# A change to a kernel

A Trainium2 kernel in raw Bass. Each change is traced through the code before it is run; then its result is given, and at the end why.

## The inputs

The reference program's inputs, by name, type and shape:

~~~text
x: float32 [16, 64, 512]
ctx_1024: float32 [16, 1601, 512]
L0_xattn_Wq1: float32 [512, 512]
L0_xattn_Wk1: float32 [512, 512]
L0_xattn_Wv1: float32 [512, 512]
L0_xattn_Wq2: float32 [512, 512]
L0_xattn_Wk2: float32 [512, 512]
L0_xattn_Wv2: float32 [512, 512]
L0_xattn_fc1_w: float32 [512, 512]
L0_xattn_fc1_b: float32 [512]
L0_xattn_fc2_w: float32 [512, 512]
L0_xattn_fc2_b: float32 [512]
L0_xattn_ln1_g: float32 [512]
L0_xattn_ln1_b: float32 [512]
L0_xattn_ln2_g: float32 [512]
L0_xattn_ln2_b: float32 [512]
L0_xattn_ln3_g: float32 [512]
L0_xattn_ln3_b: float32 [512]
L0_attn_W_in: float32 [1536, 512]
L0_attn_conv_w: float32 [768, 4]
L0_attn_conv_b: float32 [768]
L0_attn_W_gates: float32 [1536, 768]
L0_attn_b_gates: float32 [1536]
L0_attn_forget_base: float32 [768]
L0_attn_W_out: float32 [512, 768]
L0_ffn_gate_w: float32 [8, 512]
L0_ffn_gate_proj_w: float32 [8, 1024, 512]
L0_ffn_up_proj_w: float32 [8, 1024, 512]
L0_ffn_down_proj_w: float32 [8, 512, 1024]
~~~

## The kernel

This version passes the check below. Parts that the changes do not touch are left out, as marked.

~~~python
from contextlib import ExitStack
import concourse.bass as bass
from concourse import mybir
from concourse.alu_op_type import AluOpType as ALU
ACT = mybir.ActivationFunctionType
AX_X = mybir.AxisListType.X
F32 = mybir.dt.float32
U32 = mybir.dt.uint32
F32R = mybir.dt.float32r
I16 = mybir.dt.int16
P = 128
B, S, D = 16, 64, 512
T = B * S
NT = T // P
DC = D // P
# ... lines 16 to 21 left out
HC = HID // P
NE, TOPK, FF = 8, 2, 1024
FC = FF // P
CAP = int(1.25 * T / NE)
SLOTS = TOPK * CAP
# ... lines 27 to 29 left out
TRASH = NE * SLOTS
EPS = 1e-5
SCALE = float((D // 16) ** -0.5)
NEG = -1e38
FLOOR = -5e37
PIECES = ((0, 512, 512), (512, KA - 512, KH * P - 512))
ATANH_TERMS = 9
def dense_groups():
    g = [("m1", c) for c in range(DC)]
# ... lines 39 to 51 stand in the diff
    g += [("t2", i) for i in second] + [("f2", i) for i in first]
    g += [("f1", c, 1) for c in range(DC)] + [("f2", i) for i in second]
    g += [("t4", i) for i in first]
# ... lines 55 to 62 stand in the diff
def weight_units():
# ... lines 64 to 73 stand in the diff
        def sb(name, shape, dt=F32):
            return ctx.enter_context(nc.sbuf_tensor(name, shape, dt))
        def sem(name):
            return ctx.enter_context(nc.semaphore(name))
        ps = ctx.enter_context(nc.psum_tensor("ps", [P, 8, 512], F32))
        group_at = {name: (g % 8, g // 8) for g, name in enumerate(dense_groups())}
        filled = [sem(f"filled{k}") for k in range(8)]
        evacuated = [sem(f"evacuated{k}") for k in range(8)]
        def bank(*g):
            return ps[:, group_at[g][0], :]
        def wait_bank_free(pe, *g):
            k, use = group_at[g]
            if use:
                pe.wait_ge(evacuated[k], use)
        def wait_filled(eng, *g):
            eng.wait_ge(filled[group_at[g][0]], group_at[g][1] + 1)
        def wait_evacuated(eng, *g):
            eng.wait_ge(evacuated[group_at[g][0]], group_at[g][1] + 1)
        def signals_filled(ins, *g):
            ins.then_inc(filled[group_at[g][0]], 1)
        def signals_evacuated(ins, *g):
            ins.then_inc(evacuated[group_at[g][0]], 1)
        units = weight_units()
        unit_at = {name: u for u, name in enumerate(units)}
# ... lines 98 to 105 left out
        big = sb("big", [P, BIG])
        xr = sb("xr", [P, NT, D])
        hr_base = -(-nc.sbuf_base // 32) * 32
        hr = sb("hr", [P, NT, D])
        ident = sb("ident", [P, P])
# ... lines 111 to 116 left out
        lnw = sb("lnw", [P, 7, D])
# ... lines 118 to 134 left out
        lac = sb("lac", [P, 8, HC])
# ... lines 136 to 149 left out
        def at(off, *shape):
            n = 1
            for x in shape:
                n *= x
            assert off + n <= BIG, (off, shape)
            v = big[:, off:off + n]
            if len(shape) == 2:
                v = v.rearrange("p (a b) -> p a b", b=shape[1])
            return v
# ... lines 159 to 162 left out
            assert off + n <= BIG, (off, shape)
            return nc.alloc_sbuf_tensor_at(name, [P, *shape], F32R, offset=base + 4 * off)
        def rounded_hr(name, tile):
            return nc.alloc_sbuf_tensor_at(name, [P, D], F32R, offset=hr_base + 4 * tile * D)
# ... lines 167 to 177 stand in the diff
        cT = [at(o, DC, SK) for o in (23812, 17408)]
        es, kpad = at(30216, KA + 1), at(31050, KA + 1)
        pts, osb = at(31884, KH + 1, P), at(32780, D)
        oT = [rounded("oT_high", 13312, DC, T), rounded("oT_low", 33296, DC, T)]
        uraw = [at(17408 + r * HID, HID) for r in range(4)]
        usplit = [[rounded(f"u{r}{part}", 20480 + 4 * HID * part + r * HID, HID) for part in range(2)] for r in range(4)]
        fbias, spread = rounded("fbias", 37392, D), rounded("spread", 37904, P)
        hsT = [[rounded(f"hT{h}{part}", 4096 * part + 2048 * h, DC, 512) for part in range(2)] for h in range(2)]
        f1T = [rounded(f"f1T{part}", 26624 + 2048 * part, DC, 512) for part in range(2)]
        f1raw = [at(30720 + j * 512, 512) for j in range(2)]
        xhc, gel, alp, bet = (at(o, HC, 512) for o in (8192, 26624, 29696, 32768))
        xcT = [rounded(f"xcT{part}", 11264 + 3072 * part, HC, 512) for part in range(2)]
        sgi = [at(35840 + j * 512, 512) for j in range(2)]
# ... lines 191 to 201 left out
        hid = [at(26240 + j * SLOTS, SLOTS) for j in range(2)]
# ... lines 203 to 205 left out
        yg = [at(33920 + j * 2 * D, TOPK, D) for j in range(4)]
        ytail = at(38016, D)
        ye = [at(j * NS * D, NS, D) for j in range(2)]
        xe = [hflat[:, j * NS * D:(j + 1) * NS * D].rearrange("p (s d) -> p s d", d=D) for j in range(2)]
        xs = nc.dram_tensor("xs", (TRASH + TOPK * T, D), F32, kind="Internal").ap()
        ys = nc.dram_tensor("ys", (TRASH, D), F32, kind="Internal").ap()
        x_in = [sem(f"x_in{j}") for j in range(4)]
        consts_in, lnw_in, wq1_in, wq2_in, wv1_in = map(sem, ("consts_in", "lnw_in", "wq1_in", "wq2_in", "wv1_in"))
        u_in = [sem(f"u_in{r}") for r in range(4)]
        u_high, u_low, u_rows = map(sem, ("u_high", "u_low", "u_rows"))
        t_high, f1_high, f1_low, xc_first, xc_high, xc_low, xr_biased, fb_high, fb_low = map(
            sem, ("t_high", "f1_high", "f1_low", "xc_first", "xc_high", "xc_low", "xr_biased", "fb_high", "fb_low"))
# ... lines 218 to 224 stand in the diff
        pad_cleared, e_done, cnt_done, misc_done, misc_read = map(
            sem, ("pad_cleared", "e_done", "cnt_done", "misc_done", "misc_read"))
        len_step, shifted, bias_done, exp_done = map(sem, ("len_step", "shifted", "bias_done", "exp_done"))
        st_step, gap_done, factor_done, norm_done = map(sem, ("st_step", "gap_done", "factor_done", "norm_done"))
        pt_done = [sem(f"pt_done{s}") for s in range(2)]
        pt_evac = [sem(f"pt_evac{s}") for s in range(2)]
        pv_done, o_copied, o_done, o_high, o_evac = map(sem, ("pv_done", "o_copied", "o_done", "o_high", "o_evac"))
        conv_step, lac_step, lac_done = map(sem, ("conv_step", "lac_step", "lac_done"))
        alpha_done, square_done, alpha_reset, beta_done = map(sem, ("alpha_done", "square_done", "alpha_reset", "beta_done"))
        rec_step, gated, g_high, g_low = map(sem, ("rec_step", "gated", "g_high", "g_low"))
        rt_shift, rt_exp, rt_step, oh_done, idx_done = map(sem, ("rt_shift", "rt_exp", "rt_step", "oh_done", "idx_done"))
        scattered = sem("scattered")
        w_in = [sem(f"w_in{j}") for j in range(RING)]
        xe_in = [sem(f"xe_in{j}") for j in range(2)]
        w_high, w_low, xt_done, xt_high, xt_low = map(sem, ("w_high", "w_low", "xt_done", "xt_high", "xt_low"))
        gu_done, silu_done, hid_done, hid_high, hid_low, down_done, tail_high, y_evac = map(
            sem, ("gu_done", "silu_done", "hid_done", "hid_high", "hid_low", "down_done", "tail_high", "y_evac"))
        y_out = [sem(f"y_out{j}") for j in range(2)]
        y_all = sem("y_all")
        yg_in = [sem(f"yg_in{j}") for j in range(4)]
        mix_step, out_ready, out_done = map(sem, ("mix_step", "out_ready", "out_done"))
# ... lines 246 to 256 left out
        def _(sp):
            def load(dst, src, signal):
                sp.dma_start(dst, src).then_inc(signal, 16)
# ... lines 260 to 267 left out
            for t, name in ((ident[:], "ident"), (own, "own"), (cmask, "cmask"), (kidx_self, "kidx_self"),
                            (sel, "sel"), (tri[:], "tri"), (ones[:], "ones"), (convw[:], "convw"), (fc1b[:], "fc1b"),
# ... lines 270 to 273 left out
            weights(wv1, a["wv1"], wv1_in)
            weights(wq2T, a["wq2T"], wq2_in)
            weights(wk2T, a["wk2T"], wq2_in)
            load(lnw[:], a["lnw"].partition_broadcast(P), lnw_in)
            def load_context(n):
                j = n % 2
                load(nat[j][:, 0:KT, :], a["ctx"][n, 0:KT * P, :].rearrange("(p k) d -> p k d", k=KT), nat_in[j])
                load(nat[j][0:TAIL, KT, :], a["ctx"][n, KT * P:SK, :], nat_in[j])
            def load_columns(n):
                load(cT[n % 2], a["ctxT"][n].rearrange("p (c k) -> p c k", c=DC), ct_in[n % 2])
# ... lines 284 to 294 stand in the diff
                sp.wait_ge(e_done, n + 1)
                load_columns(n + 2)
                sp.wait_ge(pv_done, n + 1)
                load_context(n + 2)
            sp.wait_ge(e_done, B)
            for u, (name, k, *h) in enumerate(units):
                if u >= 4:
                    sp.wait_ge(u_low, u - 3)
                wide = name in ("fg", "ig")
                rows = a["gate_units" if wide else "dense_units"]
                at_unit = {"z2": 0, "f1": DC, "f2": 2 * DC, "xh": 3 * DC, "ga": 3 * DC + HC, "wo": 3 * DC + 2 * HC,
                           "fg": 0, "ig": HC}[name] + k
                load(uraw[u % 4] if wide else uraw[u % 4][:, 0:D], rows[at_unit], u_in[u % 4])
            def load_unit(n, f, first=False):
                if not first:
                    sp.wait_ge(w_low, n * FC + (f - RING + 1))
# ... lines 311 to 316 left out
            wait_filled(sp, "ga", HC - 1, 1)
            for f in range(2):
                load_unit(0, f, first=True)
            sp.wait_ge(rec_step, 3 * (2 * HC - 1) + 2)
            for f in range(2, RING):
                load_unit(0, f, first=True)
            for i in range(NT):
                wait_filled(sp, "wo", i)
            sp.wait_ge(scattered, 16 * NT * TOPK)
# ... lines 326 to 329 left out
            def expert_loads(n, j, last=False):
                for f in range(FC):
                    load_unit(n, f)
                    if f == 0 and not last:
                        sp.wait_ge(xt_done, n * NS)
# ... lines 335 to 340 left out
            for i in range(NT):
                sp.wait_ge(out_ready, i + 1)
                sp.dma_start(out_rows[:, i, :], xr[:, i, :]).then_inc(out_done, 16)
            sp.wait_ge(out_done, 16 * NT)
        @block.tensor
        def _(pe):
            def product(g, cols, pairs):
                wait_bank_free(pe, *g)
                for k, (lhsT, rhs) in enumerate(pairs):
                    mm = nc.tensor.matmul(bank(*g)[:, 0:cols], lhsT, rhs, start=(k == 0), stop=(k == len(pairs) - 1))
                signals_filled(mm, *g)
            def transpose_rows(g, rows):
                wait_bank_free(pe, *g)
                for c in range(DC):
                    mm = nc.tensor.transpose(bank(*g)[:, c * P:(c + 1) * P], rows[:, c * P:(c + 1) * P], ident[:])
                signals_filled(mm, *g)
# ... lines 357 to 364 left out
            for i in range(NT):
                pe.wait_ge(ln_norm[0], i + 1)
                transpose_rows(("t0", i), hr[:, i, :])
            for c in range(DC):
                wait_evacuated(pe, "m1", c)
            for h in range(2):
                for i in range(4 * h, 4 * h + 4):
                    wait_evacuated(pe, "t0", i)
                for c in range(DC):
                    product(("gt", c, h), 512, [(m1[:, d, tok(c)], hT[:, d, half(h)]) for d in range(DC)])
            for h in range(2):
                for c in range(DC):
                    wait_evacuated(pe, "gt", c, h)
                wait_bank_free(pe, "e", h)
                for q in range(4):
                    for d in range(DC):
                        mm = nc.tensor.matmul(bank("e", h)[:, q * P:(q + 1) * P], gT[:, d, tok(4 * h + q)],
# ... lines 382 to 409 stand in the diff
                    product(("q", c, h), 512, [(m2[:, d, tok(c)], hT[:, d, half(h)]) for d in range(DC)])
            for h in range(2):
                for c in range(DC):
                    wait_evacuated(pe, "q", c, h)
# ... lines 414 to 479 left out
            def columns(name, c, h, x):
                u, chunks = unit_at[name, c, h], len(x[0])
                pe.wait_ge(u_low, u + 1)
                wait_bank_free(pe, name, c, h)
                for k in range(chunks):
                    mm = three_terms(bank(name, c, h), [w[:, tok(k)] for w in usplit[u % 4]], [part[k] for part in x],
                                     k == 0, k == chunks - 1)
                signals_filled(mm, name, c, h)
            def chunks_of(parts, n):
                return [[part[:, k, :] for k in range(n)] for part in parts]
# ... lines 490 to 503 left out
            def split_transposes(name, h):
                for i in range(4 * h, 4 * h + 4):
                    if name == "t2":
                        pe.wait_ge(ln_norm[2], i + 1)
                    else:
                        pe.wait_ge(ln_norm[4], i + 1)
                    transpose_rows((name, i), hr[:, i, :])
            def wait_split(name, h):
                for i in range(4 * h, 4 * h + 4):
                    wait_evacuated(pe, name, i)
# ... lines 514 to 517 left out
            def fc2_half(h):
                pe.wait_ge(fb_low, 2)
                for k in range(DC):
# ... lines 521 to 523 left out
                    for q in range(4):
                        g = ("f2", 4 * h + q)
                        if k == 0:
                            wait_bank_free(pe, *g)
                            nc.tensor.matmul(bank(*g), spread[:], fbias[:], start=True, stop=False)
                        mm = three_terms(bank(*g), [part[:, k, tok(q)] for part in f1T],
                                         [w[:, 0:D] for w in usplit[u % 4]], False, k == DC - 1)
                        if k == DC - 1:
                            signals_filled(mm, *g)
                    if k < DC - 1:
                        mm.then_inc(u_rows, 1)
            split_transposes("t2", 0)
            fc1_half(0)
            split_transposes("t2", 1)
# ... lines 538 to 561 stand in the diff
                    pe.wait_ge(g_low, HC * h + k + 1)
                    for q in range(4):
                        g = ("wo", 4 * h + q)
                        if k == 0:
                            wait_bank_free(pe, *g)
                        mm = three_terms(bank(*g), [part[h][k][:, tok(q)] for part in (gated_high, gated_low)],
                                         [w[:, 0:D] for w in usplit[u % 4]], k == 0, k == HC - 1)
                        if k == HC - 1:
# ... lines 570 to 575 stand in the diff
            wait_bank_free(pe, "lg")
            for i in range(NT):
                wait_evacuated(pe, "t5", i)
                for d in range(DC):
                    mm = nc.tensor.matmul(bank("lg")[:, i * NE:(i + 1) * NE], hT5[:, d, tok(i)], gwT[:, d, :],
                                          start=(d == 0), stop=(d == DC - 1))
            signals_filled(mm, "lg")
# ... lines 583 to 585 left out
            for i in range(NT):
                for k in range(i + 1):
                    mm = nc.tensor.matmul(bank("rk")[:, i * W:(i + 1) * W], (tri if k == i else ones)[:],
                                          oh[:, TOPK * k:TOPK * k + TOPK, :].rearrange("p k e -> p (k e)"),
                                          start=(k == 0), stop=(k == i))
            signals_filled(mm, "rk")
# ... lines 592 to 648 left out
            expert(nth(0, 0), 0, nth(1, 0), first=True)
# ... lines 650 to 654 left out
        def _(act):
            def copy_out(dst, src_bank, g):
                wait_filled(act, *g)
                signals_evacuated(nc.scalar.copy(dst, src_bank), *g)
            def transposed_out(name, i, into=hT):
                copy_out(into[:, :, i * P:(i + 1) * P], bank(name, i).rearrange("p (c t) -> p c t", t=P), (name, i))
            for c in range(DC):
                copy_out(m1[:, c, :], bank("m1", c), ("m1", c))
            for i in range(NT):
                transposed_out("t0", i)
# ... lines 665 to 687 stand in the diff
                act.wait_ge(u_in[u % 4], 16 * (u // 4 + 1))
                if u >= 4:
                    wait_unit_used(act, u - 4)
                w = HID if units[u][0] in ("fg", "ig") else D
                nc.scalar.copy(usplit[u % 4][0][:, 0:w], uraw[u % 4][:, 0:w]).then_inc(u_high, 1)
# ... lines 693 to 705 left out
            def factors(n):
                j = n % 2
                act.wait_ge(gap_done, n + 1)
                nc.scalar.activation(s_work[:, j, 4:6], s_work[:, j, 2:4], ACT.Exp, scale=SCALE).then_inc(factor_done, 1)
# ... lines 710 to 714 left out
            for n in range(B + 1):
# ... lines 716 to 727 left out
                if n == 3:
                    nc.scalar.copy(fbias[:], lnw[:, 6, :]).then_inc(fb_high, 1)
# ... lines 730 to 732 left out
            def transposed_high(name, h):
                for i in range(4 * h, 4 * h + 4):
                    wait_filled(act, name, i)
                    q = i % 4
                    nc.scalar.copy(hsT[h][0][:, :, q * P:(q + 1) * P],
                                   bank(name, i).rearrange("p (c t) -> p c t", t=P)).then_inc(t_high, 1)
# ... lines 739 to 758 left out
            def conv_high(c, h):
                wait_evacuated(act, "xh", c, h)
                nc.scalar.copy(xcT[0][:, c, :], xhc[:, c, :]).then_inc(xc_high, 1)
# ... lines 762 to 764 left out
            for h in range(2):
                for c in range(HC):
                    wait_filled(act, "xh", c, h)
                    if h:
                        act.wait_ge(rec_step, 3 * c + 2)
                    nc.scalar.activation(xhc[:, c, :], bank("xh", c, h), ACT.Identity, bias=convb[:, c:c + 1],
                                         scale=convw[:, c, 3:4]).then_inc(xc_first, 1)
                    unit_high(unit_at["xh", c, h] + 4)
# ... lines 773 to 775 left out
                        conv_high(c - 1, h)
                for c in range(HC):
                    if h:
                        act.wait_ge(g_low, c + 1)
# ... lines 780 to 785 stand in the diff
                    wait_filled(act, "fg", c, h)
                    signals_evacuated(nc.scalar.activation(alp[:, c, :], bank("fg", c, h), ACT.Sigmoid,
                                                           bias=bgate[:, c:c + 1]), "fg", c, h)
                    unit_high(unit_at["fg", c, h] + 4)
                if h == 0:
                    transposed_high("t4", 1)
                    act.wait_ge(lac_step, LAC_STEPS)
                for c in range(HC):
                    wait_evacuated(act, "fg", c, h)
                    nc.scalar.activation(alp[:, c, :], alp[:, c, :], ACT.Exp, scale=lac[:, 7, c:c + 1]).then_inc(alpha_done, 1)
# ... lines 796 to 799 left out
                for c in range(HC):
# ... lines 801 to 803 left out
                    wait_filled(act, "ig", c, h)
# ... lines 805 to 816 left out
            nc.scalar.activation(lg[:], lg[:], ACT.Exp).then_inc(rt_exp, 1)
# ... lines 818 to 848 left out
            for i in range(NT):
                wait_filled(act, "wo", i)
# ... lines 851 to 863 left out
        def _(dve):
            V = nc.vector
            def norm_stats(L, i, src):
                V.bn_stats(stats[:, i, :], src).then_inc(ln_stats[L], 1)
                dve.wait_ge(ln_stats[L], i + 1)
                V.bn_aggr(mv[:, i, :], stats[:, i, :]).then_inc(ln_mv[L], 1)
            def norm_apply(L, i, src):
                dve.wait_ge(ln_rstd[L], i + 1)
                V.tensor_scalar(hr[:, i, :], src, mv[:, i, 0:1], rstd[:, i:i + 1],
                                ALU.subtract, ALU.mult).then_inc(ln_norm[L], 1)
            scaled = [0]
            def norm_gain(L, i, into, bias):
                dve.wait_ge(ln_rstd[L], i + 1)
                V.scalar_tensor_tensor(hr[:, i, :], hr[:, i, :], mv[:, i, 0:1], lnw[:, 2 * (L - 1), :],
                                       ALU.subtract, ALU.mult).then_inc(ln_scaled, 1)
                scaled[0] += 1
                dve.wait_ge(ln_scaled, scaled[0])
                V.scalar_tensor_tensor(into, hr[:, i, :], rstd[:, i:i + 1], bias, ALU.mult, ALU.add).then_inc(ln_norm[L], 1)
            def bc(col):
                return col.unsqueeze(2).to_broadcast([P, 4, P])
            def mask4(m):
                return m.unsqueeze(1).to_broadcast([P, 4, P])
            for i in range(NT):
                if i % 2 == 0:
                    dve.wait_ge(x_in[i // 2], 16)
                norm_stats(0, i, xr[:, i, :])
                if i:
                    norm_apply(0, i - 1, xr[:, i - 1, :])
            norm_apply(0, NT - 1, xr[:, NT - 1, :])
            dve.wait_ge(consts_in, 16 * 19)
            steps = [0]
            def chained(ins):
                steps[0] += 1
                ins.then_inc(sa_step, 1)
                dve.wait_ge(sa_step, steps[0])
            hs = [slice(0, 4), slice(4, 8)]
# ... lines 900 to 905 stand in the diff
            for h in range(2):
                wait_filled(dve, "len", h)
                signals_evacuated(V.tensor_copy(lens[:, hs[h]], bank("len", h)[:, 0:4]), "len", h)
                wait_evacuated(dve, "len", h)
                chained(V.reciprocal(rlen[:, hs[h]], lens[:, hs[h]]))
                V.tensor_tensor(onel[:, hs[h]], rlen[:, hs[h]], lens[:, hs[h]], ALU.mult).then_inc(sa_step, 1)
                steps[0] += 1
                chained(V.tensor_tensor(pad[:, hs[h], :], mask4(kidx_self), bc(lens[:, hs[h]]), ALU.is_ge))
                chained(V.scalar_tensor_tensor(sP[:, hs[h], :], pad[:, hs[h], :], NEG, sP[:, hs[h], :],
                                               ALU.mult, ALU.add))
                chained(V.tensor_reduce(mx[:, hs[h]], sP[:, hs[h], :], AX_X, ALU.max))
                V.tensor_tensor(sP[:, hs[h], :], sP[:, hs[h], :], bc(mx[:, hs[h]]), ALU.subtract).then_inc(sa_shift, 1)
            for h in range(2):
                dve.wait_ge(sa_exp, h + 1)
                chained(V.tensor_reduce(rsum[:, hs[h]], sP[:, hs[h], :], AX_X, ALU.add))
# ... lines 921 to 938 stand in the diff
                ins.then_inc(lac_step, 1)
# ... lines 940 to 945 stand in the diff
            lac_chained(V.tensor_tensor(lac[:, 2, :], lac[:, 1, :], lac[:, 3, :], ALU.mult))
            V.tensor_tensor(lac[:, 3, :], lac[:, 2, :], lac[:, 2, :], ALU.mult).then_inc(lac_step, 1)
            V.memset(lac[:, 4, :], 1.0 / (2 * ATANH_TERMS - 1)).then_inc(lac_step, 1)
            lsteps[0] += 2
            dve.wait_ge(lac_step, lsteps[0])
            for k in range(ATANH_TERMS - 2, 0, -1):
                lac_chained(V.tensor_tensor(lac[:, 4, :], lac[:, 4, :], lac[:, 3, :], ALU.mult))
                lac_chained(V.tensor_scalar(lac[:, 4, :], lac[:, 4, :], 1.0 / (2 * k + 1), None, ALU.add))
            lac_chained(V.tensor_tensor(lac[:, 4, :], lac[:, 4, :], lac[:, 3, :], ALU.mult))
            V.tensor_scalar(lac[:, 5, :], fbase[:], 0.0, -8.0, ALU.max, ALU.mult).then_inc(lac_step, 1)
            lsteps[0] += 1
            lac_chained(V.scalar_tensor_tensor(lac[:, 6, :], lac[:, 4, :], 1.0, lac[:, 2, :], ALU.add, ALU.mult))
            lac_chained(V.scalar_tensor_tensor(lac[:, 7, :], lac[:, 6, :], -16.0, lac[:, 5, :], ALU.mult, ALU.add))
# ... lines 959 to 964 left out
            def count_keys(n):
                dve.wait_ge(e_done, n + 1)
                V.tensor_scalar(kpad[:, 0:KA], e_cols, 0.0, None, ALU.not_equal,
                                ALU.add, accum_out=s_cnt[:, n % 2:n % 2 + 1]).then_inc(cnt_done, 1)
# ... lines 969 to 976 left out
            def shift(n):
# ... lines 978 to 980 left out
                V.tensor_scalar(kpad[:, 0:KA], kidx[:, 0:KA], length, NEG, ALU.is_ge, ALU.mult).then_inc(len_step, 1)
                dve.wait_ge(len_step, 3 * n + 2)
                V.tensor_tensor(c[:, j, 11:12], c[:, j, 11:12], length, ALU.mult).then_inc(len_step, 1)
# ... lines 984 to 988 left out
                V.tensor_scalar(c[:, j, 0:1], s_stat[:, j, 0:1], -SCALE, None, ALU.mult).then_inc(bias_done, 1)
            def normaliser(n):
# ... lines 991 to 997 left out
                V.tensor_tensor(c[:, j, 6:8], c[:, j, 4:6], sums, ALU.mult).then_inc(st_step, 1)
                dve.wait_ge(st_step, 4 * n + 2)
                V.tensor_tensor(c[:, j, 8:9], c[:, j, 6:7], c[:, j, 7:8], ALU.add).then_inc(st_step, 1)
# ... lines 1001 to 1004 left out
                V.scalar_tensor_tensor(c[:, j, 10:11], c[:, j, 9:10], c[:, j, 11:12], c[:, j, 4:5],
                                       ALU.mult, ALU.mult).then_inc(norm_done, 1)
# ... lines 1007 to 1010 left out
            for n in range(B + 1):
# ... lines 1012 to 1022 left out
                if n == 4:
                    dve.wait_ge(fb_high, 1)
                    V.memset(spread[:].bitcast(F32), 1.0 / S).then_inc(fb_low, 1)
                    V.tensor_tensor(fbias[S:P, :], lnw[S:P, 6, :], fbias[S:P, :].bitcast(F32), ALU.subtract).then_inc(fb_low, 1)
            output_low(B - 1)
            dve.wait_ge(lnw_in, 16)
# ... lines 1029 to 1039 left out
            def third_norm(i):
                dve.wait_ge(xr_biased, i + 1)
                norm_gain(3, i, xr[:, i, :], xr[:, i, :])
                dve.wait_ge(ln_norm[3], i + 1)
# ... lines 1044 to 1066 left out
            def convolve(c, h):
# ... lines 1068 to 1070 left out
                for k in range(3):
                    back = 3 - k
                    ins = V.scalar_tensor_tensor(dst[:, :, back:S], src[:, :, 0:S - back], convw[:, c, k:k + 1],
                                                 dst[:, :, back:S], ALU.mult, ALU.add)
                    if k < 2:
                        taps[0] += 1
                        ins.then_inc(conv_step, 1)
# ... lines 1078 to 1080 left out
            def conv_low(c, h):
                dve.wait_ge(xc_high, HC * h + c + 1)
                V.tensor_tensor(xcT[1][:, c, :], xhc[:, c, :], xcT[0][:, c, :].bitcast(F32), ALU.subtract).then_inc(xc_low, 1)
# ... lines 1084 to 1091 left out
            def start_recurrent():
                transposed_low("t4", 0)
            fc2_norms(0, [nothing] * 7)
            fc2_norms(1, [start_recurrent] + [convolve_next(c) for c in range(HC)])
            conv_low(HC - 1, 0)
            def gated_rest(c, h):
# ... lines 1098 to 1103 stand in the diff
                for c in range(HC):
                    k = HC * h + c
                    dve.wait_ge(alpha_done, k + 1)
                    V.tensor_tensor(bet[:, c, :], alp[:, c, :], alp[:, c, :], ALU.mult).then_inc(square_done, 1)
                    dve.wait_ge(square_done, k + 1)
                    V.memset(alp[:, c, :].rearrange("p (b s) -> p b s", s=S)[:, :, 0:1], 0.0).then_inc(alpha_reset, 1)
                for c in range(HC):
                    k = h * HC + c
                    wait_evacuated(dve, "ig", c, h)
                    dve.wait_ge(beta_done, k + 1)
                    V.tensor_tensor(bet[:, c, :], bet[:, c, :], sgi[k % 2], ALU.mult).then_inc(rec_step, 1)
                    dve.wait_ge(rec_step, 3 * k + 1)
                    V.tensor_tensor(bet[:, c, :], bet[:, c, :], xhc[:, c, :], ALU.mult).then_inc(rec_step, 1)
                    dve.wait_ge(rec_step, 3 * k + 2)
                    dve.wait_ge(alpha_reset, k + 1)
                    V.tensor_tensor_scan(bet[:, c, :], alp[:, c, :], bet[:, c, :], 0.0,
                                         ALU.mult, ALU.add).then_inc(rec_step, 1)
                    dve.wait_ge(rec_step, 3 * k + 3)
                    V.tensor_tensor(gel[:, c, :], gel[:, c, :], bet[:, c, :], ALU.mult).then_inc(gated, 1)
# ... lines 1123 to 1127 left out
                    gated_rest(c, h)
                if h == 0:
                    for c in range(2, HC):
                        conv_low(c - 2, 1)
# ... lines 1132 to 1143 stand in the diff
                ins.then_inc(rt_step, 1)
                dve.wait_ge(rt_step, rsteps[0])
            def over_e(col, n=NT):
                return col.unsqueeze(2).to_broadcast([P, n, NE])
            wait_filled(dve, "lg")
            signals_evacuated(V.tensor_copy(lg[:], bank("lg")[:, 0:NT * NE].rearrange("p (i e) -> p i e", e=NE)), "lg")
# ... lines 1150 to 1153 left out
            rt_chained(V.tensor_reduce(rsum[:], lg[:], AX_X, ALU.add))
            rt_chained(V.reciprocal(rinv[:], rsum[:]))
            rt_chained(V.tensor_tensor(lg[:], lg[:], over_e(rinv[:]), ALU.mult))
# ... lines 1157 to 1193 left out
            def results_out(n, j, half):
# ... lines 1195 to 1200 left out
                V.tensor_tensor(ye[j][0:LAST, NS - 1, :], ps[0:LAST, 4 + NS - 1, :], ytail[0:LAST, :],
                                ALU.add).then_inc(y_evac, 1)
            def expert(n, j, half=None, first=False, last=False):
                for f in range(FC):
# ... lines 1205 to 1208 left out
                    V.tensor_tensor(hid[f % 2], sg[f % 2], ps[:, 2 + f % 2, 0:SLOTS], ALU.mult).then_inc(hid_done, 1)
# ... lines 1210 to 1232 left out
            for i in range(NT):
                dve.wait_ge(yg_in[i % 4], 32 * (i // 4 + 1))
                for k in range(TOPK):
                    V.scalar_tensor_tensor(xr[:, i, :], yg[i % 4][:, k, :], rt[:, 1, TOPK * i + k:TOPK * i + k + 1],
                                           xr[:, i, :], ALU.mult, ALU.add).then_inc(mix_step if k == 0 else out_ready, 1)
                    if k == 0:
                        dve.wait_ge(mix_step, i + 1)
        @block.gpsimd
        def _(pool):
            G = nc.gpsimd
# ... lines 1243 to 1270 stand in the diff
                w = HID if units[u][0] in ("fg", "ig") else D
                pool.wait_ge(u_high, u + 1)
                G.tensor_tensor(usplit[u % 4][1][:, 0:w], uraw[u % 4][:, 0:w], usplit[u % 4][0][:, 0:w].bitcast(F32),
                                ALU.subtract).then_inc(u_low, 1)
            def fc1_low(c, h):
                k = DC * h + c
                pool.wait_ge(f1_high, k + 1)
                G.tensor_tensor(f1T[1][:, c, :], f1raw[k % 2], f1T[0][:, c, :].bitcast(F32), ALU.subtract).then_inc(f1_low, 1)
            for u in range(DC):
                unit_low(u)
            for q in range(4):
                norm_scale(2, q)
                unit_low(DC + q)
            for c in range(DC):
                norm_scale(2, 4 + c)
                fc1_low(c, 0)
                unit_low(unit_at["f1", c, 0] + 4)
            for k in range(DC):
                unit_low(unit_at["f2", k, 0] + 4)
            def norm_scales(h, q):
                if q < 4:
                    norm_scale(3, 4 * h + q)
                if 1 <= q < 5:
                    norm_scale(4, 4 * h + q - 1)
            for c in range(DC):
                fc1_low(c, 1)
                unit_low(unit_at["f1", c, 1] + 4)
                norm_scales(0, c)
            norm_scales(0, 4)
            for k in range(DC):
                unit_low(unit_at["f2", k, 1] + 4)
# ... lines 1302 to 1311 stand in the diff
            for i in range(NT):
                for k in range(TOPK):
                    G.indirect_dma_start(xs, bass.IndirectOffsetOnAxis(scat[:, TOPK * i + k:TOPK * i + k + 1], 0),
                                         hr[:, i, :], None).then_inc(scattered, 16)
# ... lines 1316 to 1334 left out
def kernel(**inputs):
# ... lines 1336 to 1346 left out
    same = (rows // S) == (keys // S)
# ... lines 1348 to 1354 left out
    columns = np.concatenate([keys_a, keys_b])
# ... lines 1356 to 1391 left out
~~~

## The check

Each version is built for the chip and then run in the instruction-level simulator with its race detector on. The run must end, and the outputs must be finite and agree with the reference within bounds. A version can fail by a data race, a semaphore race, a deadlock, NaN or inf, wrong values, a read of memory that it has not written, or a refusal by the build. The simulator fills memory that was never written with NaN and refuses most reads of bytes that still belong to an earlier tile. The race detector takes semaphore waits and drains, with what follows from them, as order. Queue order serves between TensorE's matmuls and transposes, except in the row-tile case below; on another engine it does not order a compute instruction's write after an earlier compute instruction's read, whatever the distance. It also counts as data races, when nothing orders them, two engines on one PSUM bank and 32-partition quadrant, reads included; two matmuls from different row tiles of one tiling mode into one bank and quadrant; and two Pool instructions in which different Q7 cores both read or both write the same 16 partitions, the cores being counted from each operand's start partition. A wait on an engine's compute instruction covers its earlier compute instructions. Most reads of SBUF or PSUM bytes last written under another tensor's name are refused, padding included.

## Change 1, to the kernel above

~~~diff
--- before.py
+++ after.py
@@ -39,13 +39,13 @@
     g += [("t0", i) for i in range(NT)]
     g += [("gt", c, h) for h in range(2) for c in range(DC)]
     g += [("e", h) for h in range(2)]
-    g += [("v", i) for i in range(NT)]
-    g += [("len", h) for h in range(2)]
-    g += [("m2", c) for c in range(DC)]
+    g += [("v", 0), ("v", 1), ("len", 0), ("v", 2), ("len", 1)] + [("v", i) for i in range(3, NT)]
     g += [("pt", i) for i in range(NT)]
     g += [("z", i) for i in range(NT)]
-    g += [("t1", i) for i in range(NT)]
-    g += [("q", c, h) for h in range(2) for c in range(DC)]
+    g += [("m2", c) for c in range(DC)]
+    for h in range(2):
+        g += [("t1", i) for i in range(4 * h, 4 * h + 4)]
+        g += [("q", c, h) for c in range(DC)]
     first, second = range(4), range(4, NT)
     g += [("z2", i) for i in range(NT)]
     g += [("t2", i) for i in first] + [("f1", c, 0) for c in range(DC)]
@@ -55,8 +55,10 @@
     g += [(name, c, 0) for name in ("xh", "ga", "fg") for c in range(HC)]
     g += [("t4", i) for i in second]
     g += [("ig", c, 0) for c in range(HC)]
-    g += [(name, c, 1) for name in ("xh", "ga", "fg", "ig") for c in range(HC)]
-    g += [("wo", i) for i in range(NT)]
+    g += [(name, c, 1) for name in ("xh", "ga") for c in range(HC)]
+    g += [("wo", i) for i in first]
+    g += [(name, c, 1) for name in ("fg", "ig") for c in range(HC)]
+    g += [("wo", i) for i in second]
     g += [("t5", i) for i in range(NT)]
     g += [("lg",), ("rk",)]
     return g
@@ -64,10 +66,11 @@
     u = [("z2", k) for k in range(DC)]
     for h in range(2):
         u += [("f1", c, h) for c in range(DC)] + [("f2", k, h) for k in range(DC)]
-    for h in range(2):
-        u += [(name, c, h) for name in ("xh", "ga", "fg", "ig") for c in range(HC)]
-    for h in range(2):
-        u += [("wo", k, h) for k in range(HC)]
+    u += [(name, c, 0) for name in ("xh", "ga", "fg", "ig") for c in range(HC)]
+    u += [(name, c, 1) for name in ("xh", "ga") for c in range(HC)]
+    u += [("wo", k, 0) for k in range(HC)]
+    u += [(name, c, 1) for name in ("fg", "ig") for c in range(HC)]
+    u += [("wo", k, 1) for k in range(HC)]
     return u
 def perceiver_program(nc, a, out):
     with ExitStack() as ctx:
@@ -167,11 +170,12 @@
         HT = 34920
         hT = at(HT, DC, T)
         wq1T, wk1T, m1 = at(6656, DC, D), at(8704, DC, D), at(10752, DC, D)
-        wq2T, wk2T, gT = at(12800, DC, D), at(14848, DC, D), at(27712, DC, T)
-        wv1, sP, m2, vv = at(31808, DC, D), at(33856, NT, P), at(21504, DC, D), at(17408, NT, D)
+        wq2T, wk2T, gT = at(13312, DC, D), at(15360, DC, D), at(27712, DC, T)
+        wv1, sP, vv = at(31808, DC, D), at(33856, NT, P), at(17408, NT, D)
+        m2 = wv1
         ne, pad, sT = at(6656, NT, P), at(7680, NT, P), at(8704, NT, P)
-        own, cmask, kidx_self, sel = (at(16896 + k * P, P) for k in range(4))
-        zeros = at(23552, D)
+        own, cmask, kidx_self, sel = (at(9728 + k * P, P) for k in range(4))
+        zeros = at(33856, D)
         CW = (KT + 1) * D
         nat = [at(j * CW, KT + 1, D) for j in range(2)]
         qT = at(13312, DC, T)
@@ -218,7 +222,7 @@
         zero_set, xs_zeroed, consts_set = sem("zero_set"), sem("xs_zeroed"), sem("consts_set")
         ln_stats, ln_mv, ln_veps, ln_rstd, ln_norm = (
             [sem(f"{name}{L}") for L in range(6)] for name in ("ln_stats", "ln_mv", "ln_veps", "ln_rstd", "ln_norm"))
-        ln_gain, ln_out, ln_scaled, res_sum = map(sem, ("ln_gain", "ln_out", "ln_scaled", "res_sum"))
+        ln_scaled = sem("ln_scaled")
         sa_step, sa_cnt, sa_shift, sa_exp, sa_prob = map(sem, ("sa_step", "sa_cnt", "sa_shift", "sa_exp", "sa_prob"))
         nat_in = [sem(f"nat_in{j}") for j in range(2)]
         ct_in = [sem(f"ct_in{j}") for j in range(2)]
@@ -284,11 +288,9 @@
             load_context(0)
             for h in range(2):
                 wait_filled(sp, "e", h)
-            sp.wait_ge(xs_zeroed, 16)
             load_columns(0)
-            for h in range(2):
-                for c in range(DC):
-                    wait_evacuated(sp, "q", c, h)
+            for i in range(NT):
+                wait_filled(sp, "z", i)
             load_columns(1)
             load_context(1)
             for n in range(B - 2):
@@ -382,28 +384,35 @@
                                               hT[:, d, tok(4 * h + q)], start=(d == 0), stop=(d == DC - 1))
                 signals_filled(mm, "e", h)
             pe.wait_ge(wv1_in, 16)
-            for i in range(NT):
+            def value_tile(i):
                 product(("v", i), 512, [(hT[:, d, tok(i)], wv1[:, d, :]) for d in range(DC)])
-            for h in range(2):
+            def lengths(h):
                 pe.wait_ge(sa_cnt, h + 1)
                 product(("len", h), 4, [(sel, cnt[:, 4 * h:4 * h + 4])])
+            value_tile(0)
+            value_tile(1)
+            lengths(0)
+            value_tile(2)
+            lengths(1)
+            for i in range(3, NT):
+                value_tile(i)
+            for i in range(NT):
+                pe.wait_ge(sa_prob, i // 4 + 1)
+                wait_bank_free(pe, "pt", i)
+                signals_filled(nc.tensor.transpose(bank("pt", i)[:, 0:P], sP[:, i, :], ident[:]), "pt", i)
+            for i in range(NT):
+                wait_evacuated(pe, "pt", i)
+                wait_evacuated(pe, "v", i)
+                product(("z", i), 512, [(sT[:, i, :], vv[:, i, :])])
             pe.wait_ge(wq2_in, 32)
             for c in range(DC):
                 product(("m2", c), 512, [(wq2T[:, e, tok(c)], wk2T[:, e, :]) for e in range(DC)])
-            for i in range(NT):
-                pe.wait_ge(sa_prob, i // 4 + 1)
-                wait_bank_free(pe, "pt", i)
-                signals_filled(nc.tensor.transpose(bank("pt", i)[:, 0:P], sP[:, i, :], ident[:]), "pt", i)
-            for i in range(NT):
-                wait_evacuated(pe, "pt", i)
-                wait_evacuated(pe, "v", i)
-                product(("z", i), 512, [(sT[:, i, :], vv[:, i, :])])
-            for i in range(NT):
-                pe.wait_ge(ln_out, i + 1)
-                transpose_rows(("t1", i), hr[:, i, :])
-            for c in range(DC):
-                wait_evacuated(pe, "m2", c)
             for h in range(2):
+                for i in range(4 * h, 4 * h + 4):
+                    pe.wait_ge(ln_norm[1], i + 1)
+                    transpose_rows(("t1", i), hr[:, i, :])
+                for c in range(DC):
+                    wait_evacuated(pe, "m2", c)
                 for i in range(4 * h, 4 * h + 4):
                     wait_evacuated(pe, "t1", i)
                 for c in range(DC):
@@ -538,24 +547,7 @@
             fc2_half(0)
             fc1_half(1)
             fc2_half(1)
-            def recurrent_inputs(h):
-                for name in ("xh", "ga"):
-                    for c in range(HC):
-                        columns(name, c, h, chunks_of(hsT[h], DC))
-                pe.wait_ge(xc_low, HC * h + HC)
-                for c in range(HC):
-                    columns("fg", c, h, chunks_of(xcT, HC))
-            split_transposes("t4", 0)
-            wait_split("t4", 0)
-            recurrent_inputs(0)
-            split_transposes("t4", 1)
-            for c in range(HC):
-                columns("ig", c, 0, chunks_of(xcT, HC))
-            wait_split("t4", 1)
-            recurrent_inputs(1)
-            for c in range(HC):
-                columns("ig", c, 1, chunks_of(xcT, HC))
-            for h in range(2):
+            def output_half(h):
                 for k in range(HC):
                     u = unit_at["wo", k, h]
                     pe.wait_ge(u_low, u + 1)
@@ -570,6 +562,26 @@
                             signals_filled(mm, *g)
                     if k < HC - 1:
                         mm.then_inc(u_rows, 1)
+            def recurrent_inputs(h):
+                for name in ("xh", "ga"):
+                    for c in range(HC):
+                        columns(name, c, h, chunks_of(hsT[h], DC))
+                if h:
+                    output_half(0)
+                pe.wait_ge(xc_low, HC * h + HC)
+                for c in range(HC):
+                    columns("fg", c, h, chunks_of(xcT, HC))
+            split_transposes("t4", 0)
+            wait_split("t4", 0)
+            recurrent_inputs(0)
+            split_transposes("t4", 1)
+            for c in range(HC):
+                columns("ig", c, 0, chunks_of(xcT, HC))
+            wait_split("t4", 1)
+            recurrent_inputs(1)
+            for c in range(HC):
+                columns("ig", c, 1, chunks_of(xcT, HC))
+            output_half(1)
             for i in range(NT):
                 pe.wait_ge(ln_norm[5], i + 1)
                 transpose_rows(("t5", i), hr[:, i, :])
@@ -665,23 +677,24 @@
             for h in range(2):
                 for c in range(DC):
                     copy_out(gT[:, c, h * 512:(h + 1) * 512], bank("gt", c, h), ("gt", c, h))
-            for i in range(NT):
-                copy_out(vv[:, i, :], bank("v", i), ("v", i))
-            for c in range(2):
-                copy_out(m2[:, c, :], bank("m2", c), ("m2", c))
-            for h in range(2):
+            def self_exp(h):
                 act.wait_ge(sa_shift, h + 1)
                 hs = slice(4 * h, 4 * h + 4)
                 nc.scalar.activation(sP[:, hs, :], sP[:, hs, :], ACT.Exp, scale=SCALE).then_inc(sa_exp, 1)
-            for c in range(2, DC):
+            for i in range(NT):
+                copy_out(vv[:, i, :], bank("v", i), ("v", i))
+                if i in (3, 4):
+                    self_exp(i - 3)
+            for i in range(NT):
+                copy_out(sT[:, i, :], bank("pt", i)[:, 0:P], ("pt", i))
+            for c in range(DC):
                 copy_out(m2[:, c, :], bank("m2", c), ("m2", c))
-            for i in range(NT):
-                copy_out(sT[:, i, :], bank("pt", i)[:, 0:P], ("pt", i))
-            for i in range(NT):
-                transposed_out("t1", i)
-            act.wait_ge(lac_step, 2)
-            nc.scalar.activation(lac[:, 1, :], lac[:, 0, :], ACT.Exp).then_inc(lac_done, 1)
             for h in range(2):
+                for i in range(4 * h, 4 * h + 4):
+                    transposed_out("t1", i)
+                if h == 0:
+                    act.wait_ge(lac_step, 2)
+                    nc.scalar.activation(lac[:, 1, :], lac[:, 0, :], ACT.Exp).then_inc(lac_done, 1)
                 for c in range(DC):
                     copy_out(qT[:, c, h * 512:(h + 1) * 512], bank("q", c, h), ("q", c, h))
             def unit_high(u):
@@ -780,6 +793,9 @@
                     wait_filled(act, "ga", c, h)
                     signals_evacuated(nc.scalar.activation(gel[:, c, :], bank("ga", c, h), ACT.Gelu), "ga", c, h)
                     unit_high(unit_at["ga", c, h] + 4)
+                    if h and c == HC - 1:
+                        for k in range(HC):
+                            unit_high(unit_at["wo", k, 0] + 4)
                     if c == 0:
                         conv_high(HC - 1, h)
                 for c in range(HC):
@@ -900,6 +916,8 @@
             for h in range(2):
                 e4 = bank("e", h).rearrange("p (q k) -> p q k", k=P)
                 wait_filled(dve, "e", h)
+                if h == 0:
+                    dve.wait_ge(xs_zeroed, 16)
                 chained(V.scalar_tensor_tensor(ne[:, hs[h], :], e4, 0.0, mask4(own), ALU.not_equal, ALU.mult))
                 signals_evacuated(V.tensor_tensor(sP[:, hs[h], :], e4, mask4(cmask), ALU.add), "e", h)
                 V.tensor_reduce(cnt[:, hs[h]], ne[:, hs[h], :], AX_X, ALU.add).then_inc(sa_cnt, 1)
@@ -921,18 +939,6 @@
                 chained(V.reciprocal(rinv[:, hs[h]], rsum[:, hs[h]]))
                 chained(V.tensor_tensor(rinv[:, hs[h]], rinv[:, hs[h]], onel[:, hs[h]], ALU.mult))
                 V.tensor_tensor(sP[:, hs[h], :], sP[:, hs[h], :], bc(rinv[:, hs[h]]), ALU.mult).then_inc(sa_prob, 1)
-            added = [0]
-            def residual(name, i, into):
-                wait_filled(dve, name, i)
-                ins = V.tensor_tensor(into, into, bank(name, i), ALU.add)
-                signals_evacuated(ins, name, i)
-                wait_evacuated(dve, name, i)
-            for i in range(NT):
-                residual("z", i, hr[:, i, :])
-                norm_stats(1, i, hr[:, i, :])
-                if i:
-                    norm_apply(1, i - 1, hr[:, i - 1, :])
-            norm_apply(1, NT - 1, hr[:, NT - 1, :])
             lsteps = [0]
             def lac_chained(ins):
                 lsteps[0] += 1
@@ -940,6 +946,18 @@
                 dve.wait_ge(lac_step, lsteps[0])
             lac_chained(V.tensor_scalar(lac[:, 1, :], fbase[:], -1.0, None, ALU.mult))
             lac_chained(V.tensor_tensor(lac[:, 0, :], fbase[:], lac[:, 1, :], ALU.min))
+            dve.wait_ge(lnw_in, 16)
+            def residual(name, i, into):
+                wait_filled(dve, name, i)
+                ins = V.tensor_tensor(into, into, bank(name, i), ALU.add)
+                signals_evacuated(ins, name, i)
+                wait_evacuated(dve, name, i)
+            for i in range(NT):
+                residual("z", i, hr[:, i, :])
+                norm_stats(1, i, hr[:, i, :])
+                if i:
+                    norm_gain(1, i - 1, hr[:, i - 1, :], lnw[:, 1, :])
+            norm_gain(1, NT - 1, hr[:, NT - 1, :], lnw[:, 1, :])
             dve.wait_ge(lac_done, 1)
             lac_chained(V.tensor_scalar(lac[:, 2, :], lac[:, 1, :], 2.0, None, ALU.add))
             lac_chained(V.reciprocal(lac[:, 3, :], lac[:, 2, :]))
@@ -1098,6 +1116,13 @@
                 dve.wait_ge(g_high, HC * h + c + 1)
                 V.tensor_tensor(gated_low[h][c][:], gel[:, c, :], gated_high[h][c][:].bitcast(F32),
                                 ALU.subtract).then_inc(g_low, 1)
+            def last_norms(h):
+                for i in range(4 * h, 4 * h + 4):
+                    residual("wo", i, xr[:, i, :])
+                    norm_stats(5, i, xr[:, i, :])
+                    if i % 4:
+                        norm_apply(5, i - 1, xr[:, i - 1, :])
+                norm_apply(5, 4 * h + 3, xr[:, 4 * h + 3, :])
             for h in range(2):
                 if h == 0:
                     transposed_low("t4", 1)
@@ -1132,12 +1157,7 @@
                         convolve(c, 1)
                     for c in range(HC - 2, HC):
                         conv_low(c, 1)
-            for i in range(NT):
-                residual("wo", i, xr[:, i, :])
-                norm_stats(5, i, xr[:, i, :])
-                if i:
-                    norm_apply(5, i - 1, xr[:, i - 1, :])
-            norm_apply(5, NT - 1, xr[:, NT - 1, :])
+                last_norms(h)
             rsteps = [0]
             def rt_chained(ins):
                 rsteps[0] += 1
@@ -1243,28 +1263,21 @@
             G.memset(consts[:, 0:1], -0.5).then_inc(consts_set, 1)
             G.memset(consts[:, 1:2], 1.0 + 1e-6).then_inc(consts_set, 1)
             G.memset(zeros, 0.0).then_inc(zero_set, 1)
-            pool.wait_ge(zero_set, 1)
-            pool.dma_start(xs[0:TRASH, :].rearrange("(r p) d -> p r d", p=P),
-                           zeros.unsqueeze(1).to_broadcast([P, TRASH // P, D])).then_inc(xs_zeroed, 16)
             pool.wait_ge(consts_set, 2)
             def norm_scale(L, i):
                 pool.wait_ge(ln_mv[L], i + 1)
                 G.tensor_scalar(veps[:, i:i + 1], mv[:, i, 1:2], EPS, None, ALU.add).then_inc(ln_veps[L], 1)
                 pool.wait_ge(ln_veps[L], i + 1)
                 G.tensor_tensor(rstd[:, i:i + 1], veps[:, i:i + 1], consts[:, 0:1], ALU.pow).then_inc(ln_rstd[L], 1)
-            def gain_and_bias(i):
-                pool.wait_ge(ln_norm[1], i + 1)
-                G.tensor_tensor(hr[:, i, :], hr[:, i, :], lnw[:, 0, :], ALU.mult).then_inc(ln_gain, 1)
-                pool.wait_ge(ln_gain, i + 1)
-                G.tensor_tensor(hr[:, i, :], hr[:, i, :], lnw[:, 1, :], ALU.add).then_inc(ln_out, 1)
             for i in range(NT):
                 norm_scale(0, i)
+            pool.wait_ge(zero_set, 1)
+            pool.wait_ge(wq2_in, 32)
+            pool.dma_start(xs[0:TRASH, :].rearrange("(r p) d -> p r d", p=P),
+                           zeros.unsqueeze(1).to_broadcast([P, TRASH // P, D])).then_inc(xs_zeroed, 16)
             pool.wait_ge(lnw_in, 16)
             for i in range(NT):
                 norm_scale(1, i)
-                if i:
-                    gain_and_bias(i - 1)
-            gain_and_bias(NT - 1)
             for i in range(NT):
                 G.tensor_tensor(xr[:, i, :], xr[:, i, :], lnw[:, 5, :], ALU.add).then_inc(xr_biased, 1)
             def unit_low(u):
@@ -1302,10 +1315,15 @@
             for c in range(HC):
                 norm_scales(1, c)
                 unit_low(unit_at["xh", c, 0] + 4)
-            for u in range(unit_at["ga", 0, 0] + 4, len(units)):
+            for u in range(unit_at["ga", 0, 0] + 4, unit_at["fg", 0, 1] + 4):
                 unit_low(u)
-            for i in range(NT):
-                norm_scale(5, i)
+            for q in range(4):
+                norm_scale(5, q)
+                unit_low(unit_at["fg", 0, 1] + 4 + q)
+            for u in range(unit_at["fg", 0, 1] + 8, len(units)):
+                unit_low(u)
+            for q in range(4):
+                norm_scale(5, 4 + q)
             pool.wait_ge(idx_done, 2)
             pool.wait_ge(ln_norm[5], NT)
             pool.wait_ge(xs_zeroed, 16)
~~~

### Trace

**Step 1. The hunks in order.**
- `dense_groups`: `len` moves between `v` groups, `m2` moves after `z`, and `t1`/`q` are interleaved by half. `wo` is split around `fg`/`ig` of half 1.
- `weight_units`: the `wo` units of half 0 move before `fg`/`ig` of half 1.
- Layout of `big`: `wq2T` 13312, `wk2T` 15360, `m2 = wv1`, `own`/`cmask`/`kidx_self`/`sel` from 9728, `zeros` at 33856.
- Semaphores `ln_gain`, `ln_out` and `res_sum` go; `ln_scaled` stays.
- SP: the `xs_zeroed` wait goes, and the `q` evacuation waits become `z` filled waits.
- PE: `value_tile`, `lengths`, `pt`, `z`, `m2`, then `t1`/`q` per half, with `output_half(0)` inside `recurrent_inputs(1)`.
- ACT: `self_exp` after `v` 3 and 4, `m2` later, `lac` exp after the first `t1` half, and `wo` `unit_high` calls after `ga`.
- DVE: an `xs_zeroed` wait, `norm_gain(1, ...)` in place of `norm_apply`, and `last_norms(h)`.
- Pool: the zeroing DMA is later, `gain_and_bias` goes, and `norm_scale(5, ...)` is split.

**Step 2. PSUM banks at the front.** `m1` holds 0-3, `t0` 4-11, `gt` 12-19, `e` 20-21, `v0` 22, `v1` 23, `len0` 24, `v2` 25, `len1` 26, `v3..v7` 27-31, `pt` 32-39, `z` 40-47, `m2` 48-51. `len0` is bank 0, use 3, and waits for group 16 (`gt`), which ACT evacuates. `v4` is group 28, bank 4, and waits for `e0`, which DVE evacuates before it waits on `len`. `v7` (31, bank 7) waits for `v1`, copied by ACT before any `self_exp`. `self_exp(0)` follows the copy of `v3` and needs `sa_shift` 1, hence only `len0`. `self_exp(1)` follows `v4` and needs `len1`, already issued. `pt0` (32, bank 0) waits for `len0`, which DVE has evacuated. There is no cycle.

**Step 3. Does `m2 = wv1` overwrite a live operand?** ACT writes `m2` after `wait_filled` on `m2`, and all `v` matmuls precede those on PE. A wait on an engine's compute instruction covers its earlier compute instructions, so that write is ordered. `vv` (17408..21504) is last read by `z`, and `load_columns(1)` waits for all eight `z` groups.

**Step 4. Do `zeros` and `sP` collide?** Both start at 33856, and `sP` holds 8 × 128 = 1024 elements, to 34880, below `HT = 34920`. The DMA reads `zeros` (33856..34368). DVE's first `sP` write comes after `dve.wait_ge(xs_zeroed, 16)`. Pool needs only `zero_set` 1 and `wq2_in` 32 after norm 0, so DVE's wait is met. The SP wait that vanished guarded old `zeros` at 23552..24064 under `cT[0]` (from 23812); new `zeros` is outside it.

**Step 5. Do the moved weights fit?** `wq2T` is 13312..15360 and `wk2T` 15360..17408, exactly under `qT` (13312..17408). ACT writes `qT` after a `q` group is filled, later on PE than `m2`, so both weights have been read.

**Step 6. Who else owns 9728..10240?** The four masks stand at 9728, 9856, 9984 and 10112, each 128 elements. `wk1T = at(8704, DC, D)` has 4 × 512 = 2048 elements and covers 8704..10752. All four therefore lie inside `wk1T`, in its chunks `d` = 2 (9728..10240). Before, they stood at 16896..17408, just past `wk2T` (14848..16896), and shared bytes with no startup weight.

**Step 7. What orders the mask loads against `wk1T`?** SP issues `for t, name in ((ident[:], "ident"), (own, "own"), (cmask, "cmask"), ...` among its first loads, before `weights(wv1, ...)`. `wk1T` is the operand for `m1`, PE's first groups; its load and the `m1` products are in left-out lines. In the printed lines no wait on `m1` or `wq1_in` stands before this loop, and the diff adds none. With both loads on SP, the Trainium skill's page "DMA: Bandwidth & Descriptors" says DMAs through one engine or queue are not ordered and that the ordering is the completion semaphore. So the mask write and the `wk1T` write are unordered, and so are the mask write and PE's read of `wk1T` for `m1`. DVE's `wait_ge(consts_in, 16 * 19)` orders only the later users of the masks. The old layout shared no bytes with anything needing a wait there. Lines 260-267 are hidden, so an incidental wait for `m1` cannot be excluded, though `ident` in the same loop is wanted early by the `t0` transposes. In values, 512 columns of `wk1T` may hold masks, or the masks may hold weights.

**Step 8. Is `nat[1]` safe with its earlier load?** `cT[1]` at 17408 and `qT` at 13312 fit `CW` = 6656, so `nat[1]` is 6656..13312. It covers `ne`, `pad`, `sT`, the masks and `m1`. SP waits for `z` filled; `z` follows `pt` evacuation and `sa_prob` 2, which follow DVE's mask and `pad` use; `sel` and `m1` are read earlier on PE. The load is ordered.

**Step 9. Norm 1 and the `lac` chain.** DVE waits on `lnw_in` before `lnw[:, 0, :]`. `norm_gain` waits on `ln_rstd[1]` and on `ln_scaled`, counted by `scaled[0]`: 1 for the first trip, 8 for the last, and the later norms continue it. ACT's `lac_step` 2 is met before the residuals. DVE's `lac_done` wait follows all `ln_norm[1]` increments, so `t1` and the exp can proceed.

**Step 10. The split `wo`.** ACT's six additional `unit_high` calls run from `wo` 4 to `fg` 3 of half 1, matching the unit list. Pool's first range ends at `unit_at["fg", 0, 1] + 4`, so every `wo` half-0 `u_low` is given before `norm_scale(5, 0)` waits on `ln_mv[5]`. PE needs `g_low` 1 to 6, from DVE's half 0, and `last_norms(0)` follows that. `conv_low(c, 1)` precedes `last_norms(0)`, so PE's later `xc_low` wait is met. `wait_unit_used` and the homes of `gated_high` are left out. No cycle is visible.

**Step 11. Weighing.** The one fault found is the placement of `own`, `cmask`, `kidx_self` and `sel` over `wk1T` at startup, with no printed wait between the mask DMAs and `wk1T`'s load or PE's reading. It is met in the first loads, on every schedule, and a race detector would report it before any value comparison. Wrong values would be the second form. The forecast is a data race; the remaining doubt lies in hidden lines 260-267.

Verdict before the run: it fails with a data race (chance of passing: 12 in 100).

### Result

The version failed with a data race.

~~~text
RaceCondition: Single-core race (core 0)
WRITE(big) without proper synchronization with prior op WRITE(big) that updates wq1_in to 32, but this WRITE only waited on wq1_in >= 0. Both are SDMA packets (numbered per (queue, engine) ring, over the whole run, in the order their producers registered them): prior is packets on HWDGE queue of SP (qSPDynamicHW) engines 0,1,2,3,4,5,6,7,8,9,10,11,12,13,14,15 (#2 on engine 0); current is packets on HWDGE queue of SP (qSPDynamicHW) engines 0,1,2,3,4,5,6,7,8,9,10,11,12,13,14,15 (#7 on engine 0): same ring (engine 0), but no packet from #2 up to (not including) #7 carries DMB or WB, and a bit on t [cut]
Prior Instruction I-112 :  SP DMACopy out=[dt.float32@big_set+8704:[[39016, 128], [512, 4], [1, 512]]] in=[dt.float32@in_wk1T_set:[[512, 128], [65536, 4], [1, 512]]] queue=qSPDynamicHW mode=Copy oob_is_err=True cce_op=AluOpType.bypass single_packet=False ant_dge_precooked=True  update:S[wq1_in]+=16
Current Instruction I-117 :  SP DMACopy out=[dt.float32@big_set+9728:[[39016, 128], [1, 128]]] in=[dt.float32@in_own_set:[[128, 128], [1, 128]]] queue=qSPDynamicHW mode=Copy oob_is_err=True cce_op=AluOpType.bypass single_packet=False ant_dge_precooked=True  update:S[consts_in]+=16
~~~

## Trying a fix

Steps 6 and 7 found this fault. I-112 loads `wk1T` at 8704 (`wq1_in` to 32); I-117 loads `own` at 9728 inside it, waiting for `wq1_in >= 0`. The ring clause is cut after "a bit on t". Disjoint bytes for the masks end the overlap: moving `wq2T` freed 12800..13312, exactly their 512 columns.

~~~diff
--- before.py
+++ after.py
@@ -175,5 +175,5 @@
         m2 = wv1
         ne, pad, sT = at(6656, NT, P), at(7680, NT, P), at(8704, NT, P)
-        own, cmask, kidx_self, sel = (at(9728 + k * P, P) for k in range(4))
+        own, cmask, kidx_self, sel = (at(12800 + k * P, P) for k in range(4))
         zeros = at(33856, D)
         CW = (KT + 1) * D
~~~

The masks now end at 13312, between `m1` (10752..12800) and `wq2T`, so all four mask loads leave `wk1T`. `nat[1]` (6656..13312) still covers them, but its load waits for `z`, after DVE's and PE's last mask reads. The remaining risk is a second fault that the early stop hid: `kpad` begins at 31050 and reaches into `m2 = wv1`, and any early clearing of padding is in left-out lines. A pass is likely. Chance of passing: 77 in 100.

The patched version passed the check.

The pass confirms that the moved masks end the overlap with the `wk1T` load and that no second fault shows under the check; the patched version was not run on a chip. The patch cures the fault without an added wait and gives up nothing of the change but the masks' place at 9728. The forecast's reach of `kpad` into `m2` rests on `KA`, and its range of `nat[1]` on `KT`; the definitions of both are left out.

## Why change 1 failed

The deciding rule is in the message and agrees with the Trainium skill's "DMA: Bandwidth & Descriptors": one queue or engine does not order a DMA's write after an earlier DMA's write; a wait on the earlier one's completion semaphore does. Before the change the masks began at 16896, where `wk2T` ended, so no wait on a startup weight's load was needed. A chip could be harmed: `wk1T` and the masks cannot both hold their data in these bytes; not run.

The trace in hindsight. The forecast was right by the right cause: steps 6 and 7, which decide it, hold. Step 7 rested partly on left-out lines 260-267; the message settles that doubt for the two loads. It names the write against the write; step 7's second pair, the mask write against PE's read of `wk1T`, is likely but not named. Step 10 left `wait_unit_used` and the homes of `gated_high` open; the pass of the patched version shows no fault there under the check.

To carry over. When a layout change moves small constants into a large shared buffer, compute each new range against every buffer that is live or whose load is in flight at that time. Where two DMA writes overlap, even on one queue, the second must be ordered after the first's completion, and also after the last read of the first's data; where both data are needed at once, only disjoint bytes help.
